# Macaron block: expert feed-forward, selective state-space layer, expert feed-forward

A Trainium2 kernel in raw Bass, and a series of changes to it. Each change is traced through the code, then its result is given.

The first block normalises 2048 token rows in `x_tok`, routes each to one of eight experts, gathers them into 23 slot tiles with indirect DMA on the Pool queue, runs the two expert matmuls on TensorE, and scatters the results to `x_rows`. Sync then reloads `x_tok` from `x_rows`. The second block runs the convolution, the softplus step size and the state recurrence, and then repeats the expert feed-forward into `out`. Rings of buffers carved from one `phase` tensor hold the working tiles of both blocks, and PSUM banks are addressed by hand. Within each block explicit semaphores order the engines: each DMA adds 16, most compute instructions that signal add 1, and `wait_scattered` counts the scatters on four `ys_stored` semaphores.

## The inputs

The reference program's inputs, by name, type and shape:

~~~text
L0_attn_x: float32 [2, 1024, 128]
L0_attn_W_in: float32 [128, 512]
L0_attn_conv_w: float32 [256, 4]
L0_attn_conv_b: float32 [256]
L0_attn_W_x: float32 [256, 96]
L0_attn_W_dt: float32 [64, 256]
L0_attn_b_dt: float32 [256]
L0_attn_A_log: float32 [256, 16]
L0_attn_D_skip: float32 [256]
L0_attn_W_out: float32 [256, 128]
L0_attn_ln_g: float32 [128]
L0_attn_ln_b: float32 [128]
L0_ffn_router_w: float32 [128, 8]
L0_ffn_router_b: float32 [8]
L0_ffn_w1: float32 [8, 128, 1024]
L0_ffn_w2: float32 [8, 512, 128]
~~~

## The kernel

This version passes the check below. Parts that the changes do not touch are left out, as marked.

~~~python
from contextlib import ExitStack
import concourse.bass as bass
from concourse import mybir
ALU = mybir.AluOpType
ACT = mybir.ActivationFunctionType
AX = mybir.AxisListType
F32 = mybir.dt.float32
BF16 = mybir.dt.bfloat16
I32 = mybir.dt.int32
U32 = mybir.dt.uint32
P = 128
EPS = 1e-5
GROUP = 4
def macaron_kernel(nc, x_in, W_in, conv_w, conv_b, W_x, W_dt, b_dt, A_log, D_skip, W_out, ln_g, ln_b,
                   router_w, router_b, w1, w2, out):
    B, L, D = x_in.shape
    N = B * L
    NT = N // P
    NG = NT // GROUP
    E = router_w.shape[1]
    F = w2.shape[1]
    FC = F // P
    DI = W_out.shape[0]
    NH = DI // P
    S = A_log.shape[1]
    TAPS = conv_w.shape[1]
    R = W_dt.shape[0]
    BC = R + 2 * S
    CH = 512
    NC = N // CH
    CPB = L // CH
    SLOT_TILES = (N + E * (P - 1)) // P
    PAD = TAPS - 1
    LOG_P = P.bit_length() - 1
    M_LOADS = 9 + 2 * NH
    RW = D + 4
    PROB, RSTD, SHIFT = D, D + 1, D + 2
    XS_RING, AHEAD, YS_RING = 10, 8, 4
    W1_RING, NORM_RING, TURN_RING, U_RING = 3, 4, 3, 3
    LAG = 2
    EARLY_EXPERTS = 5
    FULL = N // P
    BIG = float(1 << 30)
    ds = bass.ds
    assert D == P and NH == 2 and E == 8 and 2 * S == 32 and SLOT_TILES % 2 == 1
    with ExitStack() as ctx:
        def sb(name, shape, dt=F32):
            return ctx.enter_context(nc.sbuf_tensor(name, shape, dt))
        def sem(name):
            return ctx.enter_context(nc.semaphore(name))
        token_rows = nc.dram_tensor("token_rows", (N, RW), F32).ap()
        c_rows = nc.dram_tensor("c_rows", (S, N), F32).ap()
        x_rows = nc.dram_tensor("x_rows", (N, D), F32).ap()
        B_diag = nc.dram_tensor("B_diag", (B, S, 2, P * P), F32).ap()
# ... lines 55 to 80 left out
        conv_w_sb = sb("conv_w_sb", [P, NH, TAPS])
        conv_b_sb = sb("conv_b_sb", [P, NH])
        D_skip_sb = sb("D_skip_sb", [P, NH])
        D_diag = sb("D_diag", [P, NH, P])
        A_sb = sb("A_sb", [P, NH, S])
        neg_A = sb("neg_A", [P, NH * S])
        ln_g_sb = sb("ln_g_sb", [P, D])
        ln_b_sb = sb("ln_b_sb", [P, D])
        x_tok = sb("x_tok", [P, NT, RW])
        xn_tok = sb("xn_tok", [P, NT * D])
        xnT = sb("xnT", [P, N])
        stats = sb("stats", [P, NT, 6])
        mean_sum = sb("mean_sum", [P, NT])
        mean_diff = sb("mean_diff", [P, NT])
        spread = sb("spread", [P, NT])
        std = sb("std", [P, NT])
        var_sb = sb("var_sb", [P, NT])
        eps_sb = sb("eps_sb", [P, 1])
        rstd_try = sb("rstd_try", [P, NT])
        rstd_fix = sb("rstd_fix", [P, NT])
        o_sum = sb("o_sum", [P, NT])
        o_rstd = sb("o_rstd", [P, NT])
        W_mean = sb("W_mean", [P, NH])
        rstd, shift = x_tok[:, :, RSTD], x_tok[:, :, SHIFT]
        logits = sb("logits", [P, NT, E])
        top_logit = sb("top_logit", [P, NT])
# ... lines 107 to 130 left out
        H_RING, DECAY_RING, SCALED_RING = 4, 4, 2
        C_RING, HC_RING = 3, 3
        TB = L // P
        ACT_TILES, DIAG_TILES, DIAG_RING = TB - 2, 2, 4
        assert (C_RING + HC_RING + CPB) * L == E * 2 * F and CPB == B == NH == 2
        phase = sb("phase", [P, NH * B * (PAD + L) + 16 * CH])
        def carve(*shapes):
            views, at = [], 0
# ... lines 139 to 150 left out
        xs_sb, xsn_sb, xsT_sb, w1_tile, gate_sb, u_sb, ys_sb, lanes, tiles1, tiles2 = carve(
            (P, XS_RING, RW), (P, NORM_RING, D), (P, TURN_RING, P), (P, W1_RING, 2 * F), (P, 2, F), (P, U_RING, F),
            (P, YS_RING, D),
            (P, NT * P // 2), (P, NT * SLOT_TILES // 2), (P, NT * 2 * SLOT_TILES // 2))
        at_lane = lanes.bitcast(BF16).rearrange("p (i m k) -> p i m k", m=P, k=2)
        at_one = tiles1.bitcast(BF16).rearrange("p (i t k) -> p i t k", t=SLOT_TILES, k=2)
        at_tile = tiles2.bitcast(BF16).rearrange("p (a i t k) -> p a i t k", a=2, t=SLOT_TILES, k=2)
        xc_pre, _, soft_early = carve(
            (P, NH, B, PAD + L), (P, (8 + SCALED_RING) * CPB * CH - NH * B * (PAD + L)), (P, CPB, NH, CH))
        proj_sb = xnT[0:BC + 1, :].rearrange("p (c t) -> p c t", c=NC)
        H, dA, scaled_even, diag_even, scaled_odd, diag_odd = carve(
# ... lines 162 to 174 left out
        psum = ctx.enter_context(nc.psum_tensor("psum", [P, 8, 512], F32))
# ... lines 176 to 186 left out
        def norm_sems(tag):
            return {n: sem(f"{tag}_{n}") for n in (
                "var_ready", "std_ready", "shift_ready", "xn_even", "xn_odd")}
# ... lines 190 to 204 left out
        FF = [ffn_sems("ffn0", 0), ffn_sems("ffn1", 1)]
        FF[0].update({n: sem(f"ffn0_{n}") for n in ("router_psum", "router_ready")})
        M = {n: sem(f"m_{n}") for n in (
            "A_exp", "neg_A_ready", "pads_clear", "xc_psum", "z_psum", "xc_pre_ready", "silu_z_ready",
# ... lines 209 to 212 left out
            "w1_again", "W_centred", "o_squared", "o_std_ready", "o_scaled", "x_ready")}
        M["zeros_ready"], M["diag_clear"] = sem("m_zeros_ready"), sem("m_diag_clear")
        M["diag_stored"] = [sem(f"m_diag_stored{b}") for b in range(B)]
        M["diag_loaded"] = [sem(f"m_diag_loaded{r}") for r in range(DIAG_RING)]
# ... lines 217 to 219 left out
        def x_row(j):
            return x_tok[:, j, 0:D]
        def norm_variance(dve, s, src, arrives, tiles):
            for j in range(tiles.start, tiles.stop):
                if arrives and j % GROUP == 0:
                    signal, count = arrives[j // GROUP]
                    dve.wait_ge(signal, count)
                last = nc.vector.bn_stats(stats[:, j, :], src(j))
            norm_spread(dve, s, last, tiles)
# ... lines 229 to 237 left out
        def norm_shift(s, tiles):
            nc.vector.scalar_tensor_tensor(out=shift[:, tiles], in0=mean_sum[:, tiles], scalar=-0.5,
                                           in1=rstd[:, tiles], op0=ALU.mult, op1=ALU.mult
                                           ).then_inc(s["shift_ready"], 1)
# ... lines 242 to 252 left out
        ALL = slice(0, NT)
        def norm_statistics(dve, s, src, arrives):
            norm_variance(dve, s, src, arrives, ALL)
            norm_rstd(dve, s, ALL, 1)
        def normalise_vector(s, src, j):
            nc.vector.tensor_scalar(xn_tok[:, j * D:(j + 1) * D], src(j), x_tok[:, j, RSTD:RSTD + 1],
                                    x_tok[:, j, SHIFT:SHIFT + 1], ALU.mult, ALU.add).then_inc(s["xn_even"], 1)
        def normalise_scalar(s, src, j):
            nc.scalar.activation(xn_tok[:, j * D:(j + 1) * D], src(j), ACT.Identity, bias=x_tok[:, j, SHIFT:SHIFT + 1],
                                 scale=x_tok[:, j, RSTD:RSTD + 1]).then_inc(s["xn_odd"], 1)
        def deviation(act, s, tiles=ALL, turn=1):
            act.wait_ge(s["var_ready"], turn)
            nc.scalar.activation(std[:, tiles], spread[:, tiles], ACT.Sqrt, bias=eps_sb[:, 0:1], scale=1.0 / D
                                 ).then_inc(s["std_ready"], 1)
        def chain(dve, instruction):
            dve_count[0] += 1
            instruction.then_inc(dve_step, 1)
            dve.wait_ge(dve_step, dve_count[0])
        def keep_warm(count, bank):
            for _ in range(count):
                nc.tensor.matmul(psum[:, bank, 0:P], ident[:], ident[:], start=True, stop=True)
        def pool_chain(pool, instruction):
            pool_count[0] += 1
            instruction.then_inc(pool_step, 1)
            pool.wait_ge(pool_step, pool_count[0])
        by_token = "(j p) d -> p j d"
        def wait_scattered(engine, f):
            for k in range(YS_RING):
                engine.wait_ge(f["ys_stored"][k], f["ys_before"][k] + 16 * ((SLOT_TILES - 1 - k) // YS_RING + 1))
        def store_rows(sp, f):
            sp.wait_ge(f["row_ready"], 1)
            for g in range(0, NG, 2):
                store_group(nc.sync, f, g)
        def store_group(engine, f, g):
            engine.dma_start(token_rows[g * CH:(g + 1) * CH, :].rearrange(by_token, p=P),
                             x_tok[:, g * GROUP:(g + 1) * GROUP, :]).then_inc(f["row_stored"], 16)
        def ys_bank(t):
            return psum[:, 6 - t % 2, 0:D]
        def xsT_bank(t):
            return psum[:, 7 - 3 * (t % 2), 0:P]
        def ffn_gpsimd(pool, f, into):
            def gather(t):
                if t == FULL:
                    pool.wait_ge(f["token_row_ready"], 2)
                if t >= XS_RING:
                    pool.wait_ge(f["ys_ready"], t - XS_RING + 1)
                nc.gpsimd.indirect_dma_start(xs_sb[:, t % XS_RING, :], None, token_rows,
                                             bass.IndirectOffsetOnAxis(ap=token_row[:, t:t + 1], axis=0)
                                             ).then_inc(f["xs_loaded"][t % XS_RING], 16)
            def scatter(t):
                pool.wait_ge(f["ys_ready"], t + 1)
                nc.gpsimd.indirect_dma_start(into, bass.IndirectOffsetOnAxis(ap=token_row[:, t:t + 1], axis=0),
                                             ys_sb[:, t % YS_RING, :], None).then_inc(f["ys_stored"][t % YS_RING], 16)
            pool.wait_ge(f["row_stored"], 16 * NG)
            pool.wait_ge(f["token_row_ready"], 1)
            for t in range(AHEAD):
                gather(t)
            for t in range(SLOT_TILES):
                if t + AHEAD < SLOT_TILES:
                    gather(t + AHEAD)
                scatter(t)
            wait_scattered(pool, f)
        def ffn_vector(dve, f, arrives):
            dve.wait_ge(loaded_small, 32)
            dve.wait_ge(consts_ready, 1)
            dve.wait_ge(f["logits_psum"], NT)
            per_token = [P, NT, E]
            top = top_logit[:].unsqueeze(2).broadcast_to(per_token)
            chain(dve, nc.vector.tensor_tensor(logits[:], psum[:, 4, 0:NT * E].rearrange("p (j e) -> p j e", e=E),
                                               rstd.unsqueeze(2).broadcast_to(per_token), ALU.mult))
            norm_shift(f, ALL)
            chain(dve, nc.vector.tensor_tensor(logits[:], logits[:],
                                               router_b_sb[:].unsqueeze(1).broadcast_to(per_token), ALU.add))
            chain(dve, nc.vector.tensor_reduce(top_logit[:], logits[:], AX.X, ALU.max))
# ... lines 327 to 338 left out
            dve.wait_ge(f["shift_ready"], 1)
            nc.vector.tensor_scalar(x_tok[:, :, PROB], expo_sum[:], 0.5, None, ALU.mult).then_inc(f["row_ready"], 1)
            dve.wait_ge(f["prefix_psum"], 2)
            before_less_tile, of_tile = psum[:, 5, 0:E * NT], psum[:, 6, 0:E * NT]
# ... lines 343 to 352 left out
            chain(dve, nc.vector.tensor_tensor(slot_of[:], slot_of[:], chosen[:], ALU.mult))
            with nc.allow_low_precision(reason="a slot is a whole number below 4096"):
                chain(dve, nc.vector.tensor_reduce(slot[:], slot_of[:].rearrange("p e j -> p j e"), AX.X, ALU.add))
            nc.vector.tensor_scalar(slot_parts_i[:, 0, :], slot[:], LOG_P, None, ALU.arith_shift_right)
            chain(dve, nc.vector.tensor_scalar(slot_parts_i[:, 1, :], slot[:], P - 1, None, ALU.bitwise_and))
            chain(dve, nc.vector.tensor_copy(slot_parts[:], slot_parts_i[:]))
            def by_pairs(row, n):
                return row.rearrange("p (i k) -> p i k", k=2).unsqueeze(2).broadcast_to([P, row.shape[1] // 2, n, 2])
# ... lines 361 to 364 left out
            nc.vector.tensor_tensor(at_tile[:, 1], at_one[:], by_pairs(token_tile[:], SLOT_TILES),
                                    ALU.mult).then_inc(f["at_tile_ready"], 1)
            for g in range(NG):
                pairs = slice(g * GROUP // 2, (g + 1) * GROUP // 2)
                nc.vector.tensor_tensor(at_lane[:, pairs], by_pairs(slot_parts[:, 1, g * GROUP:(g + 1) * GROUP], P),
                                        lane_number[:].unsqueeze(1).broadcast_to([P, GROUP // 2, P, 2]),
                                        ALU.is_equal).then_inc(f["at_lane_ready"], 1)
            first, rest = slice(0, FULL), slice(FULL, SLOT_TILES)
            again = slice(0, SLOT_TILES - FULL)
            past = past_row[:].unsqueeze(1).broadcast_to([P, SLOT_TILES, E])
            chain(dve, nc.vector.tensor_tensor(tile_past[:], past,
# ... lines 376 to 396 left out
            def pick(t):
                e = nc.vector.value_load(tile_expert[0:1, t:t + 1], min_val=0, max_val=E - 1)
                if arrives:
                    dve.wait_ge(experts_landed, e + 1)
                if t >= W1_RING:
                    dve.wait_ge(f["h_g"], t - W1_RING + 1)
# ... lines 403 to 411 left out
            def give(t):
                dve.wait_ge(f["ys_psum"], t + 1)
                dve.wait_ge(f["xs_loaded"][t % XS_RING], f["xs_before"][t % XS_RING] + 16 * (t // XS_RING + 1))
                if t >= YS_RING:
                    dve.wait_ge(f["ys_stored"][t % YS_RING], f["ys_before"][t % YS_RING] + 16 * (t // YS_RING))
                nc.vector.scalar_tensor_tensor(out=ys_sb[:, t % YS_RING, :], in0=ys_bank(t),
                                               scalar=xs_sb[:, t % XS_RING, PROB:PROB + 1],
# ... lines 419 to 435 left out
        def ffn_scalar(act, f, centred):
# ... lines 437 to 440 left out
            for g in range(NG):
                act.wait_ge(f["xT_psum"], g + 1)
                nc.scalar.copy(xnT[:, g * CH:(g + 1) * CH], psum[:, g, :]).then_inc(f["xT_ready"], 1)
            if centred:
                act.wait_ge(consts_ready, 1)
# ... lines 446 to 453 left out
            def norm(t):
                act.wait_ge(f["xs_loaded"][t % XS_RING], f["xs_before"][t % XS_RING] + 16 * (t // XS_RING + 1))
                if t >= NORM_RING:
                    act.wait_ge(f["xsT_psum"], t - NORM_RING + 1)
# ... lines 458 to 460 left out
            def turn(t):
                act.wait_ge(f["xsT_psum"], t + 1)
                if t >= TURN_RING:
                    act.wait_ge(f["h_g"], t - TURN_RING + 1)
                nc.scalar.copy(xsT_sb[:, t % TURN_RING, :], xsT_bank(t)).then_inc(f["xsT_ready"], 1)
            def silu(t):
                act.wait_ge(f["h_a"], t + 1)
                if t >= 2:
                    act.wait_ge(f["u_ready"], t - 1)
                nc.scalar.activation(gate_sb[:, t % 2, :], psum[:, 2 * (t % 2), :], ACT.Silu).then_inc(f["gate_ready"], 1)
# ... lines 471 to 482 left out
        def ffn_tensor(pe, f, arrives):
# ... lines 484 to 496 left out
            def score(g):
# ... lines 498 to 500 left out
                for j in range(g * GROUP, (g + 1) * GROUP):
                    nc.tensor.matmul(psum[:, 4, j * E:(j + 1) * E], xnT[:, j * P:(j + 1) * P], router_c[:],
                                     start=True, stop=True).then_inc(f["logits_psum"], 1)
            turn_x(0)
            turn_x(1)
# ... lines 506 to 522 left out
            flat = chosen[:].rearrange("p e j -> p (e j)")
            nc.tensor.matmul(psum[:, 6, 0:E * NT], ones[:], flat, start=True, stop=True).then_inc(f["prefix_psum"], 1)
            nc.tensor.matmul(psum[:, 5, 0:E * NT], before_less[:], flat, start=True, stop=True).then_inc(f["prefix_psum"], 1)
            pe.wait_ge(f["at_tile_ready"], 1)
            for j in range(NT):
# ... lines 528 to 539 left out
            def turn(t):
                pe.wait_ge(f["xsn_ready"], t + 1)
                if t >= 2:
                    pe.wait_ge(f["xsT_ready"], t - 1)
                nc.tensor.transpose(xsT_bank(t), xsn_sb[:, t % NORM_RING, :], ident[:]).then_inc(f["xsT_psum"], 1)
            def hidden(t, part):
                k = t % 2
                if part == 0:
                    pe.wait_ge(f["xsT_ready"], t + 1)
                    pe.wait_ge(f["w1_ready"], t + 1)
                if t >= 2:
                    pe.wait_ge(f["u_ready" if part else "gate_ready"], t - 1)
                for c in range(FC):
                    last = nc.tensor.matmul(psum[:, 2 * k + part, c * P:(c + 1) * P],
                                            w1_tile[:, t % W1_RING, part * F + c * P:part * F + (c + 1) * P],
                                            xsT_sb[:, t % TURN_RING, :], start=True, stop=True)
                last.then_inc(f["h_g" if part else "h_a"], 1)
            def down(t):
                e = nc.tensor.value_load(tile_expert[0:1, t:t + 1], min_val=0, max_val=E - 1)
                pe.wait_ge(f["u_ready"], t + 1)
                if t >= 2:
                    pe.wait_ge(f["ys_ready"], t - 1)
                for c in range(FC):
                    last = nc.tensor.matmul(ys_bank(t), u_sb[:, t % U_RING, c * P:(c + 1) * P],
                                            w2_sb[:, ds(e * (FC * D) + c * D, D)], start=(c == 0), stop=(c == FC - 1))
                last.then_inc(f["ys_psum"], 1)
# ... lines 566 to 568 left out
                if not t:
                    turn(1)
                hidden(t, 1)
                if t + 2 < SLOT_TILES:
                    turn(t + 2)
                if t >= LAG:
                    down(t - LAG)
            hidden(SLOT_TILES - 1, 0)
            down(SLOT_TILES - 3)
            hidden(SLOT_TILES - 1, 1)
            down(SLOT_TILES - 2)
            down(SLOT_TILES - 1)
        with nc.Block() as block:
            @block.sync
            def _(sp):
                sp.dma_start(router_sb[:], router_w).then_inc(loaded_small, 16)
                sp.dma_start(router_b_sb[:], router_b.partition_broadcast(P)).then_inc(loaded_small, 16)
                for g in range(NG):
                    sp.dma_start(x_tok[:, g * GROUP:(g + 1) * GROUP, 0:D],
                                 x_in.rearrange("b l d -> (b l) d")[g * CH:(g + 1) * CH, :].rearrange(by_token, p=P)
                                 ).then_inc(loaded_x[g], 16)
                for e in range(E):
                    if e == EARLY_EXPERTS:
                        store_rows(sp, FF[0])
                        sp.wait_ge(loaded_w[0], 32 * EARLY_EXPERTS)
                        sp.sem_inc(experts_landed, EARLY_EXPERTS)
                        sp.wait_ge(xs_loaded[2], 16)
                    half = loaded_w[e >= EARLY_EXPERTS]
                    sp.dma_start(w1_sb[:, e * 2 * F:(e + 1) * 2 * F], w1[e]).then_inc(half, 16)
                    sp.dma_start(w2_sb[:, e * FC * D:(e + 1) * FC * D].rearrange("p (c d) -> p c d", c=FC),
                                 w2[e].rearrange("(c p) d -> p c d", p=P)).then_inc(half, 16)
                sp.wait_ge(loaded_w[1], 32 * (E - EARLY_EXPERTS))
                sp.sem_inc(experts_landed, E - EARLY_EXPERTS)
                for dst, src in (
                        (W_in_sb[:], W_in), (W_dt_sb[0:R, :], W_dt), (W_dt_sb[BC:BC + 1, :], b_dt.unsqueeze(0)),
                        (W_out_sb[:], W_out.rearrange("(h p) d -> p h d", p=P)),
                        (W_x_sb[:], W_x.rearrange("(h p) r -> p h r", p=P)),
                        (conv_w_sb[:], conv_w.rearrange("(h p) k -> p h k", p=P)),
                        (A_sb[:], A_log.rearrange("(h p) s -> p h s", p=P)),
                        *((t[:, h:h + 1], v[h * P:(h + 1) * P].unsqueeze(1)) for h in range(NH)
                          for t, v in ((conv_b_sb, conv_b), (D_skip_sb, D_skip))),
                        (ln_g_sb[:], ln_g.partition_broadcast(P)), (ln_b_sb[:], ln_b.partition_broadcast(P))):
                    sp.dma_start(dst, src).then_inc(loaded_m, 16)
                sp.wait_ge(M["zeros_ready"], 1)
                for b in range(B):
                    for half in range(2):
                        states = slice(half * S // 2, (half + 1) * S // 2)
                        sp.dma_start(B_diag[b, states].rearrange("s j (p n) -> (s j p) n", p=P).rearrange(
                            "(p r) n -> p (r n)", p=P), dt[:, 0, :]).then_inc(M["diag_clear"], 16)
                wait_scattered(sp, FF[0])
                for g in range(NG):
                    sp.dma_start(x_tok[:, g * GROUP:(g + 1) * GROUP, 0:D],
                                 x_rows[g * CH:(g + 1) * CH, :].rearrange(by_token, p=P)
                                 ).then_inc(x_back[g], 16)
            @block.gpsimd
            def _(pool):
                pool_chain(pool, nc.gpsimd.memset(ident[:], 0.0))
                nc.gpsimd.affine_select(out=ident[:], in_=ident[:], compare_op=ALU.not_equal, fill=1.0, base=0,
                                        pattern=[[-1, P]], channel_multiplier=1).then_inc(ident_ready, 1)
                pool.wait_ge(ident_ready, 1)
                nc.gpsimd.tensor_scalar(centre[:], ident[:], -1.0 / D, None, ALU.add).then_inc(centre_ready, 1)
                nc.gpsimd.memset(x_tok[:, :, SHIFT + 1:RW], 0.0)
                nc.gpsimd.memset(eps_sb[:], EPS)
                pool_chain(pool, nc.gpsimd.memset(ones[:], 1.0))
                pool_chain(pool, nc.gpsimd.affine_select(out=earlier[:], in_=ones[:], compare_op=ALU.is_ge,
                                                         fill=0.0, base=-1, pattern=[[1, P]],
                                                         channel_multiplier=-1))
                pool_chain(pool, nc.gpsimd.tensor_tensor(before_less[:], earlier[:], ones[:], ALU.subtract))
                nc.gpsimd.iota(expert_iota_i[:], [[0, NT], [1, E]], base=0, channel_multiplier=0)
                nc.gpsimd.iota(tile_base_i[:], [[P, SLOT_TILES]], base=0, channel_multiplier=0)
                lane_number_i = dt[:, 1, 0:2 * P].bitcast(I32).rearrange("p (m k) -> p m k", k=2)
                tile_number_i = dt[:, 0, 0:2 * SLOT_TILES].bitcast(I32).rearrange("p (t k) -> p t k", k=2)
                nc.gpsimd.iota(lane_number_i, [[1, P], [0, 2]], base=0, channel_multiplier=0)
                nc.gpsimd.iota(tile_number_i, [[1, SLOT_TILES], [0, 2]], base=0, channel_multiplier=0)
                nc.gpsimd.iota(token_tile_i[:], [[P, NT]], base=0, channel_multiplier=0)
                pool_chain(pool, nc.gpsimd.iota(partition_i[:], [[0, 1]], base=0, channel_multiplier=1))
                nc.gpsimd.tensor_copy(lane_number[:], lane_number_i)
                nc.gpsimd.tensor_copy(tile_number[:], tile_number_i)
                nc.gpsimd.tensor_copy(tile_base[:], tile_base_i[:])
                nc.gpsimd.tensor_copy(token_tile[:], token_tile_i[:])
                nc.gpsimd.tensor_copy(partition[:], partition_i[:])
                pool_chain(pool, nc.gpsimd.tensor_copy(expert_eighth[:], expert_iota_i[:]))
                nc.gpsimd.tensor_scalar(expert_eighth[:], expert_eighth[:], 1.0 / E, None, ALU.mult)
                nc.gpsimd.memset(minus_big[:], -BIG)
                pool_chain(pool, nc.gpsimd.memset(scan_keep[:], 1.0))
                nc.gpsimd.memset(scan_keep[:, :, 0:1], 0.0).then_inc(consts_ready, 1)
                nc.gpsimd.memset(dt[:, 0, :], 0.0).then_inc(M["zeros_ready"], 1)
                ffn_gpsimd(pool, FF[0], x_rows)
            @block.vector
            def _(dve):
                landed = [(loaded_x[g], 16) for g in range(NG)]
                norm_statistics(dve, FF[0], x_row, landed)
                ffn_vector(dve, FF[0], landed)
            @block.scalar
            def _(act):
                ffn_scalar(act, FF[0], True)
            @block.tensor
            def _(pe):
                pe.wait_ge(ident_ready, 1)
                keep_warm(8, 4)
                ffn_tensor(pe, FF[0], loaded_x)
        chunk = [slice(c * CH, (c + 1) * CH) for c in range(NC)]
        batch = [slice(b * L, (b + 1) * L) for b in range(B)]
        def two_banks(at):
            return psum[:, at:at + 2, :].rearrange("p k t -> p (k t)")
        SLOTS = 2
        dBx_bank = [two_banks(2 * (1 - slot)) for slot in range(SLOTS)]
        Y_AT = 2 * SLOTS
# ... lines 677 to 679 left out
        O_PARTS = [(0, GROUP), (GROUP, GROUP), (2 * GROUP, GROUP), (3 * GROUP, 2), (NT - 2, 2)]
        def o_rows(j, count=1):
            bank = Y_AT + 1 if j >= NT - 2 else j // GROUP
            return psum[:, bank, j % GROUP * D:(j % GROUP + count) * D]
        SKIP_BEHIND = range(8, 8 + 2 * TB, 2)
        LAST = 2
        UNITS = [(b, s, h) for b in range(B) for s in range(S) for h in range(NH)]
        PAIRS = [(b, s) for b in range(B) for s in range(S)]
        K = len(UNITS)
        KB = K // B
        def centre_W_out(dve):
            chain(dve, nc.vector.tensor_reduce(W_mean[:], W_out_sb[:], AX.X, ALU.add))
            chain(dve, nc.vector.tensor_scalar(W_mean[:], W_mean[:], 1.0 / D, None, ALU.mult))
            nc.vector.tensor_tensor(W_out_sb[:], W_out_sb[:], W_mean[:].unsqueeze(2).broadcast_to([P, NH, D]),
                                    ALU.subtract).then_inc(M["W_centred"], 1)
        EARLY_STATES = 3
        def diagonal(b, states, t):
            first = B_diag[b, states.start, t, 0:1]
            return bass.AP(first.tensor, first.offset, [[P + 1, P], [2 * P * P, states.stop - states.start], [1, 1]])
        def recurrence_sync(sp):
            def store_C(b):
                for c in range(b * CPB, (b + 1) * CPB):
                    sp.wait_ge(M["bc_ready"], c + 1)
                    sp.dma_start(c_rows[:, chunk[c]], proj_sb[R + S:BC, c, :]).then_inc(M["c_stored"][b], 16)
            def store_diagonals(b, states):
                sp.wait_ge(M["B_cols_ready"], b + 1)
                for t in range(DIAG_TILES):
                    sp.dma_start(diagonal(b, states, t), B_cols[:, b * TB + ACT_TILES + t, states],
                                 allow_slow_non_contiguous=True).then_inc(M["diag_stored"][b], 16)
            def load_diagonals(j):
                b, s = PAIRS[j]
                stores = 1 if b or s < EARLY_STATES else 2
                sp.wait_ge(M["diag_stored"][b], 16 * DIAG_TILES * stores)
                if j == 2:
                    sp.wait_ge(M["dtxT_psum"], CPB)
                if j >= DIAG_RING:
                    sp.wait_ge(M["dBx_psum"], NH * (j - DIAG_RING + 1))
                sp.dma_start(diag[j % DIAG_RING], B_diag[b, s].rearrange("j (p n) -> p j n", p=P)
                             ).then_inc(M["diag_loaded"][j % DIAG_RING], 16)
            store_C(0)
            sp.wait_ge(M["diag_clear"], 16 * 2 * B)
            store_diagonals(0, slice(0, EARLY_STATES))
            store_C(1)
            for j, (b, s) in enumerate(PAIRS):
                if j == EARLY_STATES:
                    store_diagonals(0, slice(EARLY_STATES, S))
                    store_diagonals(1, slice(0, S))
                load_diagonals(j)
                if s == 0:
                    sp.wait_ge(M["c_stored"][b], 16 * CPB)
                if j >= C_RING:
                    sp.wait_ge(M["hC_ready"], NH * (j - C_RING + 1))
                sp.dma_start(C_sb[:, j % C_RING, :], c_rows[s, batch[b]].partition_broadcast(P)
                             ).then_inc(M["C_loaded"][j % C_RING], 16)
            sp.wait_ge(M["hC_last"], LAST)
            sp.wait_ge(M["summed"], K)
            for e in range(E):
                sp.dma_start(w1_sb[:, e * 2 * F:(e + 1) * 2 * F], w1[e]).then_inc(M["w1_again"], 16)
        def recurrence_gpsimd(pool):
# ... lines 739 to 747 left out
            for b in range(B):
                rows = x_tok[:, batch_tiles[b], 0:D]
                nc.gpsimd.tensor_tensor(rows, rows, ln_b_sb[:].unsqueeze(1).broadcast_to([P, TB, D]),
                                        ALU.add).then_inc(M["x_plus_b"], 1)
            pool.wait_ge(M["x_plus_b"], B)
        def soft(c):
            return soft_early[:, c] if c < CPB else soft_late[:, c - CPB]
        def rounded(c):
            nc.vector.wait_ge(M["soft_exp_ready"], c + 1)
            nc.vector.tensor_scalar(log_err[:, c], soft(c), 1.0, -1.0, ALU.add, ALU.add).then_inc(M["round_ready"], 1)
        def lifted(c):
            nc.scalar.wait_ge(M["soft_exp_ready"], c + 1)
            nc.scalar.activation(log_err[:, c], soft(c), ACT.Identity, bias=1.0).then_inc(M["lifted"], 1)
        def times_x(engine, c):
            engine.tensor_tensor(soft(c), dt[:, :, chunk[c]], xc[:, :, chunk[c]], ALU.mult
                                    ).then_inc(M["dtx_ready"], 1)
        def exponential(c):
            nc.scalar.wait_ge(M["soft_abs_ready"], c + 1)
            nc.scalar.activation(soft(c), soft(c), ACT.Exp, scale=-1.0).then_inc(M["soft_exp_ready"], 1)
        def logarithm(c):
            nc.scalar.wait_ge(M["soft_exp_ready"], c + 1)
            nc.scalar.activation(dt[:, :, chunk[c]], soft(c), ACT.Ln, bias=1.0).then_inc(M["soft_ln_ready"], 1)
        def hold_turned(c, turned):
            nc.scalar.wait_ge(M["dtxT_psum"], c + 1)
            nc.scalar.copy(dtxT[:, c * GROUP:(c + 1) * GROUP, :].rearrange("p j m -> p (j m)"), turned
                           ).then_inc(M["dtxT_ready"], 1)
        def hold_B(b, turned):
            nc.scalar.wait_ge(M["B_cols_psum"], b + 1)
            nc.scalar.copy(B_cols[:, b * TB:(b + 1) * TB, :],
                           turned[:, 0:TB * 2 * S].rearrange("p (j r) -> p j r", r=2 * S)[:, :, 0:S]
                           ).then_inc(M["B_cols_ready"], 1)
        def turn_B(b, turned):
            nc.tensor.wait_ge(M["bc_ready"], CPB * (b + 1))
            for j in range(TB):
                c, q = divmod(b * TB + j, GROUP)
                last = nc.tensor.transpose(turned[:, j * 2 * S:(j + 1) * 2 * S],
                                           proj_sb[R:BC, c, q * P:(q + 1) * P], ident[R:BC, R:BC])
            last.then_inc(M["B_cols_psum"], 1)
        def turn_dtx(c, turned):
            nc.tensor.wait_ge(M["dtx_ready"], c + 1)
            for j in range(GROUP):
                for h in range(NH):
                    at = (j * NH + h) * P
                    last = nc.tensor.transpose(turned[:, at:at + P], soft(c)[:, h, j * P:(j + 1) * P], ident[:])
            last.then_inc(M["dtxT_psum"], 1)
        def recurrence_vector(dve):
            def gate(g):
                b, q = divmod(g, CPB)
                dve.wait_ge(M["summed"], KB * (b + 1))
                rows = silu_z[:, g * GROUP:(g + 1) * GROUP, :].rearrange("p j m -> p (j m)")
                nc.vector.tensor_tensor(rows, y_bank[q], rows, ALU.mult).then_inc(M["yz_ready"], 1)
# ... lines 799 to 846 left out
            def row_stats(tiles):
                for j in tiles:
                    dve.wait_ge(M["x_ready"], j + 1)
                    last = nc.vector.bn_stats(stats[:, j, :], x_row(j))
                return last
# ... lines 852 to 886 left out
            def hold_yzT(g):
                act.wait_ge(M["yzT_psum"], g + 1)
                nc.scalar.copy(yzT[:, :, chunk[g]].rearrange("p h (j t) -> p j h t", t=P),
                               yzT_bank[g].rearrange("p (j h t) -> p j h t", j=GROUP, h=NH)
                               ).then_inc(M["yzT_ready"], 1)
            def squares(part):
                first, count = O_PARTS[part]
                act.wait_ge(M["o_psum"], part + 1)
                for j in range(first, first + count):
                    nc.scalar.activation(dt[:, 0, j * D:(j + 1) * D], o_rows(j), ACT.Square,
                                         accum_out=o_sum[:, j:j + 1]).then_inc(M["o_squared"], 1)
            def o_deviation(b):
                act.wait_ge(M["o_squared"], TB * (b + 1))
                nc.scalar.activation(std[:, batch_tiles[b]], o_sum[:, batch_tiles[b]], ACT.Sqrt, bias=eps_sb[:, 0:1],
                                     scale=1.0 / D).then_inc(M["o_std_ready"], 1)
# ... lines 902 to 931 left out
        def recurrence_tensor(pe):
# ... lines 933 to 952 left out
            def y_at(t, h):
                return psum[:, Y_AT + t // 2, (t % 2) * NH * P + h * P:(t % 2) * NH * P + (h + 1) * P]
# ... lines 955 to 966 left out
            def skip(b, t):
                for h in range(NH):
                    nc.tensor.matmul(y_at(t, h), xc[:, h, b * L + t * P:b * L + (t + 1) * P], D_diag[:, h, :],
                                     start=False, stop=False)
# ... lines 971 to 1028 left out
            project(1)
            turn_yz(2)
            turn_yz(3)
            project(2)
            project(3)
            ffn_tensor(pe, FF[1], None)
        v_banks = [psum[:, 2 * ((c + 1) % NC):2 * ((c + 1) % NC) + NH, :] for c in range(NC)]
        B_bank = [psum[:, 1, :], psum[:, 2, :]]
        turned_bank = [v_banks[c].rearrange("p h t -> p (h t)") for c in (0, 1, 2, 1)]
        XN_VECTOR, XN_SCALAR = (0, 2, 3, 5, 7), (1, 4, 6)
        HALF = NT // B
        batch_tiles = [slice(b * HALF, (b + 1) * HALF) for b in range(B)]
        with nc.Block() as block:
            @block.sync
            def _(sp):
                recurrence_sync(sp)
                store_rows(sp, FF[1])
                wait_scattered(sp, FF[1])
            @block.gpsimd
            def _(pool):
                nc.gpsimd.memset(W_dt_sb[R:BC, :], 0.0).then_inc(M["pads_clear"], 1)
                pool.wait_ge(M["pads_clear"], 1)
                nc.gpsimd.memset(xc_pre[:, :, :, 0:PAD], 0.0).then_inc(M["pads_clear"], 1)
                pool.wait_ge(M["pads_clear"], 2)
                pool.wait_ge(M["z_psum"], NC)
                nc.gpsimd.memset(proj_sb[BC:BC + 1, :, :], 1.0).then_inc(M["pads_clear"], 1)
                pool.wait_ge(M["pads_clear"], 3)
                for c in range(CPB, NC):
                    pool.wait_ge(M["dt_ready"], c + 1)
                    times_x(nc.gpsimd, c)
                recurrence_gpsimd(pool)
                ffn_gpsimd(pool, FF[1], out.rearrange("b l d -> (b l) d"))
            @block.vector
            def _(dve):
                dve.wait_ge(loaded_m, 16 * M_LOADS)
                centre_W_out(dve)
                landed = [(x_back[g], 16) for g in range(NG)]
                norm_variance(dve, M["norm"], x_row, landed, batch_tiles[0])
                norm_rstd(dve, M["norm"], batch_tiles[0], 1)
# ... lines 1068 to 1075 left out
                for c in range(NC):
                    b, q = divmod(c, CPB)
                    for tap in range(TAPS):
                        for h in range(NH):
                            shifted = xc_pre[:, h, b, q * CH + tap:q * CH + tap + CH]
                            w = conv_w_sb[:, h, tap:tap + 1]
                            if tap == 0:
# ... lines 1083 to 1091 left out
                def error(c):
                    dve.wait_ge(M["round_ready"], c + 1)
                    nc.vector.tensor_tensor(log_err[:, c], soft(c), log_err[:, c], ALU.subtract
                                            ).then_inc(M["dve_err_ready"], 1)
                def error_below(c):
                    dve.wait_ge(M["lifted"], c - CPB + 1)
                    nc.vector.scalar_tensor_tensor(out=log_err[:, c], in0=log_err[:, c], scalar=-1.0, in1=soft(c),
                                                   op0=ALU.add, op1=ALU.subtract).then_inc(M["dve_err_ready"], 1)
                def give_back(c):
                    dve.wait_ge(M["soft_ln_ready"], c + 1)
                    dve.wait_ge(M["dve_err_ready"], c + 1)
                    nc.vector.tensor_tensor(dt[:, :, chunk[c]], dt[:, :, chunk[c]], log_err[:, c],
                                            ALU.add if c < CPB else ALU.subtract).then_inc(M["dve_log_ready"], 1)
                def delta(c):
                    dve.wait_ge(M["dve_log_ready"], c + 1)
                    nc.vector.scalar_tensor_tensor(out=dt[:, :, chunk[c]], in0=v_banks[c], scalar=0.0,
                                                   in1=dt[:, :, chunk[c]], op0=ALU.max, op1=ALU.add
                                                   ).then_inc(M["dt_ready"], 1)
                for h in range(NH):
# ... lines 1111 to 1131 left out
            def _(act):
                act.wait_ge(loaded_m, 16 * M_LOADS)
                def evacuate(g):
                    act.wait_ge(M["norm"]["xnT_psum"], g + 1)
                    nc.scalar.copy(xnT[:, g * CH:(g + 1) * CH], psum[:, NG + g, :]).then_inc(M["norm"]["xnT_ready"], 1)
                def hold(c, halves=1):
                    b, q = divmod(c, CPB)
# ... lines 1139 to 1144 left out
                def silu_gate(c):
                    act.wait_ge(M["z_psum"], c + 1)
                    nc.scalar.activation(silu_z[:, c * GROUP:(c + 1) * GROUP, :].rearrange("p j m -> p (j m)"),
                                         two_banks(NG + 2 * (c % 2)),
                                         ACT.Silu).then_inc(M["silu_z_ready"], 1)
                def silu_conv(c):
                    act.wait_ge(M["conv_step"], NH * TAPS * (c + 1))
                    nc.scalar.activation(xc[:, :, chunk[c]], xc[:, :, chunk[c]], ACT.Silu).then_inc(M["xc_ready"], 1)
                def ranks(c):
                    act.wait_ge(M["proj_psum"], c + 1)
                    nc.scalar.copy(proj_sb[0:BC, c, :], psum[0:BC, c % 2, :]).then_inc(M["bc_ready"], 1)
                def magnitude(c):
                    act.wait_ge(M["v_psum"], c + 1)
                    nc.scalar.activation(soft(c), v_banks[c], ACT.Abs).then_inc(M["soft_abs_ready"], 1)
# ... lines 1159 to 1208 left out
            def _(pe):
# ... lines 1210 to 1219 left out
                def inner(c):
# ... lines 1221 to 1223 left out
                    for h in range(NH):
                        nc.tensor.matmul(psum[:, 2 * (c % 2) + h, :], W_in_sb[:, h * P:(h + 1) * P],
                                         xnT[:, chunk[c]], start=True, stop=True).then_inc(M["xc_psum"], 1)
                def gates(c):
                    pe.wait_ge(M["norm"]["xnT_ready"], max(c, 1 + 2 * (c % 2)) + 1)
# ... lines 1229 to 1283 left out
_NAMES = ["attn_x", "attn_W_in", "attn_conv_w", "attn_conv_b", "attn_W_x", "attn_W_dt", "attn_b_dt", "attn_A_log",
          "attn_D_skip", "attn_W_out", "attn_ln_g", "attn_ln_b", "ffn_router_w", "ffn_router_b", "ffn_w1", "ffn_w2"]
def kernel(**inputs):
# ... lines 1287 to 1291 left out
    for name in _NAMES:
        a = np.ascontiguousarray(inputs["L0_" + name])
        arrays[name] = a
        args.append(nc.dram_tensor(name, a.shape, mybir.dt.from_np(a.dtype), kind="ExternalInput").ap())
    shape = inputs["L0_attn_x"].shape
    args.append(nc.dram_tensor("out", shape, F32, kind="ExternalOutput").ap())
# ... lines 1298 to 1301 left out
~~~

## The check

Each version is built for the chip and then run in the instruction-level simulator with its race detector on. The run must end, and the outputs must be finite and agree with the reference within bounds. A version can fail by a data race (a PSUM bank conflict among them), a semaphore race, a deadlock, NaN or inf, wrong values, a read of memory that it has not written, or a refusal by the build. The simulator fills memory that was never written with NaN and refuses most reads of bytes that still belong to an earlier tile.

## Change 1, to the kernel above

~~~diff
--- before.py
+++ after.py
@@ -39,6 +39,7 @@
     W1_RING, NORM_RING, TURN_RING, U_RING = 3, 4, 3, 3
     LAG = 2
     EARLY_EXPERTS = 5
+    LATE_BEHIND = (2, 5, 8)
     FULL = N // P
     BIG = float(1 << 30)
     ds = bass.ds
@@ -276,9 +277,9 @@
             instruction.then_inc(pool_step, 1)
             pool.wait_ge(pool_step, pool_count[0])
         by_token = "(j p) d -> p j d"
-        def wait_scattered(engine, f):
+        def wait_scattered(sp, f):
             for k in range(YS_RING):
-                engine.wait_ge(f["ys_stored"][k], f["ys_before"][k] + 16 * ((SLOT_TILES - 1 - k) // YS_RING + 1))
+                sp.wait_ge(f["ys_stored"][k], f["ys_before"][k] + 16 * ((SLOT_TILES - 1 - k) // YS_RING + 1))
         def store_rows(sp, f):
             sp.wait_ge(f["row_ready"], 1)
             for g in range(0, NG, 2):
@@ -311,7 +312,6 @@
                 if t + AHEAD < SLOT_TILES:
                     gather(t + AHEAD)
                 scatter(t)
-            wait_scattered(pool, f)
         def ffn_vector(dve, f, arrives):
             dve.wait_ge(loaded_small, 32)
             dve.wait_ge(consts_ready, 1)
@@ -578,7 +578,7 @@
             hidden(SLOT_TILES - 1, 1)
             down(SLOT_TILES - 2)
             down(SLOT_TILES - 1)
-        with nc.Block() as block:
+        with nc.Block(no_gpsimd_drain=True) as block:
             @block.sync
             def _(sp):
                 sp.dma_start(router_sb[:], router_w).then_inc(loaded_small, 16)
@@ -592,13 +592,17 @@
                         store_rows(sp, FF[0])
                         sp.wait_ge(loaded_w[0], 32 * EARLY_EXPERTS)
                         sp.sem_inc(experts_landed, EARLY_EXPERTS)
-                        sp.wait_ge(xs_loaded[2], 16)
+                    if e > EARLY_EXPERTS:
+                        sp.wait_ge(loaded_w[1], 32 * (e - EARLY_EXPERTS))
+                        sp.sem_inc(experts_landed, 1)
+                    if e >= EARLY_EXPERTS:
+                        sp.wait_ge(xs_loaded[LATE_BEHIND[e - EARLY_EXPERTS]], 16)
                     half = loaded_w[e >= EARLY_EXPERTS]
                     sp.dma_start(w1_sb[:, e * 2 * F:(e + 1) * 2 * F], w1[e]).then_inc(half, 16)
                     sp.dma_start(w2_sb[:, e * FC * D:(e + 1) * FC * D].rearrange("p (c d) -> p c d", c=FC),
                                  w2[e].rearrange("(c p) d -> p c d", p=P)).then_inc(half, 16)
                 sp.wait_ge(loaded_w[1], 32 * (E - EARLY_EXPERTS))
-                sp.sem_inc(experts_landed, E - EARLY_EXPERTS)
+                sp.sem_inc(experts_landed, 1)
                 for dst, src in (
                         (W_in_sb[:], W_in), (W_dt_sb[0:R, :], W_dt), (W_dt_sb[BC:BC + 1, :], b_dt.unsqueeze(0)),
                         (W_out_sb[:], W_out.rearrange("(h p) d -> p h d", p=P)),
@@ -609,12 +613,6 @@
                           for t, v in ((conv_b_sb, conv_b), (D_skip_sb, D_skip))),
                         (ln_g_sb[:], ln_g.partition_broadcast(P)), (ln_b_sb[:], ln_b.partition_broadcast(P))):
                     sp.dma_start(dst, src).then_inc(loaded_m, 16)
-                sp.wait_ge(M["zeros_ready"], 1)
-                for b in range(B):
-                    for half in range(2):
-                        states = slice(half * S // 2, (half + 1) * S // 2)
-                        sp.dma_start(B_diag[b, states].rearrange("s j (p n) -> (s j p) n", p=P).rearrange(
-                            "(p r) n -> p (r n)", p=P), dt[:, 0, :]).then_inc(M["diag_clear"], 16)
                 wait_scattered(sp, FF[0])
                 for g in range(NG):
                     sp.dma_start(x_tok[:, g * GROUP:(g + 1) * GROUP, 0:D],
@@ -766,6 +764,8 @@
             nc.scalar.activation(soft(c), soft(c), ACT.Exp, scale=-1.0).then_inc(M["soft_exp_ready"], 1)
         def logarithm(c):
             nc.scalar.wait_ge(M["soft_exp_ready"], c + 1)
+            if c == 0:
+                nc.scalar.wait_ge(M["diag_clear"], 16 * 2 * B)
             nc.scalar.activation(dt[:, :, chunk[c]], soft(c), ACT.Ln, bias=1.0).then_inc(M["soft_ln_ready"], 1)
         def hold_turned(c, turned):
             nc.scalar.wait_ge(M["dtxT_psum"], c + 1)
@@ -1038,9 +1038,15 @@
         XN_VECTOR, XN_SCALAR = (0, 2, 3, 5, 7), (1, 4, 6)
         HALF = NT // B
         batch_tiles = [slice(b * HALF, (b + 1) * HALF) for b in range(B)]
-        with nc.Block() as block:
+        with nc.Block(no_gpsimd_drain=True) as block:
             @block.sync
             def _(sp):
+                sp.wait_ge(M["zeros_ready"], 1)
+                for b in range(B):
+                    for half in range(2):
+                        states = slice(half * S // 2, (half + 1) * S // 2)
+                        sp.dma_start(B_diag[b, states].rearrange("s j (p n) -> (s j p) n", p=P).rearrange(
+                            "(p r) n -> p (r n)", p=P), dt[:, 0, :]).then_inc(M["diag_clear"], 16)
                 recurrence_sync(sp)
                 store_rows(sp, FF[1])
                 wait_scattered(sp, FF[1])
~~~

The change drops the Pool queue's `wait_scattered`, sets `no_gpsimd_drain=True` on both blocks, staggers the late expert loads, and moves the `diag_clear` stores into the second block. Two things are to be checked: whether every `diag_clear` store reads the zeros in `dt[:, 0, :]` before anything overwrites them, and whether sync's waits on `ys_stored` order all scatters before their buffers are reused.

The zeros in `dt[:, 0, :]` come from the Pool memset that raises `zeros_ready`. Sync waits for it in the second block and issues four stores of 16 each. The first `ACT.Ln` into `dt` waits for `16 * 2 * B` = 64, so the stores read zeros. `wait_scattered(sp, FF[0])` asks for 6, 6, 6 and 5 scatters, all 23, before sync leaves the first block. Both places hold.

The Pool queue decides. The memset of `scan_keep` raises `consts_ready`; `ffn_vector` waits for it, and `ys_ready` carries that order back to Pool. The next memset, of `dt`, raises `zeros_ready`, whose wait now stands on sync in the second block, and the drain is off.

Pool then opens that block with `memset(W_dt_sb[R:BC, :], 0.0)`. Its 32 rows begin at row `R`, not at row 0 as those of `dt` do, so a Q7 core may write partitions that another core zeroes in `dt`. The Trainium skill ("GPSIMD Engine Reference") says consecutive Pool instructions are no barrier between cores. Two cores may write the same sixteen partitions with no wait between them, a hazard the race detector refuses.

Verdict: it fails with a data race.

Result: the version failed with a data race.

~~~text
RaceCondition: Serialization hazard (Pool instruction with Q7 core 4 writing SBUF partitions 64-79 then Pool instruction with Q7 core 0 writing SBUF partitions 64-79): the earlier instruction is Pool instruction #30 and engine Pool is only synchronized with Pool instructions through #29 when the current instruction issues; two Q7 cores both reading, or both writing, the same 16 SBUF partitions at the same time can corrupt data and hang the Pool engine (seen on trn2 hardware). Make the Pool engine wait for the earlier instruction's completion before it issues the current one.
Earlier instruction:
I-145 :  PL Memset out=[dt.float32@dt_set:[[4096, 128], [1, 2048]]] mode=Const constant=0  update:S[m_zeros_ready]++1
Current instruction:
[cut]
~~~

## Change 2, to the kernel above

~~~diff
--- before.py
+++ after.py
@@ -276,9 +276,9 @@
             instruction.then_inc(pool_step, 1)
             pool.wait_ge(pool_step, pool_count[0])
         by_token = "(j p) d -> p j d"
-        def wait_scattered(engine, f):
+        def wait_scattered(sp, f):
             for k in range(YS_RING):
-                engine.wait_ge(f["ys_stored"][k], f["ys_before"][k] + 16 * ((SLOT_TILES - 1 - k) // YS_RING + 1))
+                sp.wait_ge(f["ys_stored"][k], f["ys_before"][k] + 16 * ((SLOT_TILES - 1 - k) // YS_RING + 1))
         def store_rows(sp, f):
             sp.wait_ge(f["row_ready"], 1)
             for g in range(0, NG, 2):
@@ -311,7 +311,6 @@
                 if t + AHEAD < SLOT_TILES:
                     gather(t + AHEAD)
                 scatter(t)
-            wait_scattered(pool, f)
         def ffn_vector(dve, f, arrives):
             dve.wait_ge(loaded_small, 32)
             dve.wait_ge(consts_ready, 1)
@@ -615,11 +614,6 @@
                         states = slice(half * S // 2, (half + 1) * S // 2)
                         sp.dma_start(B_diag[b, states].rearrange("s j (p n) -> (s j p) n", p=P).rearrange(
                             "(p r) n -> p (r n)", p=P), dt[:, 0, :]).then_inc(M["diag_clear"], 16)
-                wait_scattered(sp, FF[0])
-                for g in range(NG):
-                    sp.dma_start(x_tok[:, g * GROUP:(g + 1) * GROUP, 0:D],
-                                 x_rows[g * CH:(g + 1) * CH, :].rearrange(by_token, p=P)
-                                 ).then_inc(x_back[g], 16)
             @block.gpsimd
             def _(pool):
                 pool_chain(pool, nc.gpsimd.memset(ident[:], 0.0))
@@ -1038,9 +1032,14 @@
         XN_VECTOR, XN_SCALAR = (0, 2, 3, 5, 7), (1, 4, 6)
         HALF = NT // B
         batch_tiles = [slice(b * HALF, (b + 1) * HALF) for b in range(B)]
-        with nc.Block() as block:
+        with nc.Block(no_gpsimd_drain=True) as block:
             @block.sync
             def _(sp):
+                wait_scattered(sp, FF[0])
+                for g in range(NG):
+                    sp.dma_start(x_tok[:, g * GROUP:(g + 1) * GROUP, 0:D],
+                                 x_rows[g * CH:(g + 1) * CH, :].rearrange(by_token, p=P)
+                                 ).then_inc(x_back[g], 16)
                 recurrence_sync(sp)
                 store_rows(sp, FF[1])
                 wait_scattered(sp, FF[1])
~~~

The change drops the Pool queue's `wait_scattered`, moves sync's wait and the reload of `x_tok` into the second block, and sets `no_gpsimd_drain=True` there. Two things are to be checked: whether nothing in the second block overwrites `ys_sb` or `token_row` while a scatter still reads them, and whether every reader of the reloaded `x_tok` is ordered behind `x_back`.

`ys_sb` is carved from `phase` behind six shapes. With L = 1024 and F = 512 these take 1320 + 512 + 384 + 3072 + 1024 + 1536 = 7848 elements. Pool's early memset touches only the pads of `xc_pre`, inside the first 4 * (PAD + 1024) elements. Later contents of `phase` are computed from the normalised rows, and `token_row` is next written by the routing of `FF[1]`. Both stand behind `x_back`, whose loads sync issues only after `wait_scattered(sp, FF[0])` has counted 6 + 6 + 6 + 5 = 23 scatters. So the scatters have read first.

`landed` pairs each `x_back[g]` with 16, and one load per group raises it by 16. `norm_variance` waits for that before the first `bn_stats` of a group, and the normalising instructions need the statistics made from it. Pool's in-place add of `ln_b_sb` follows `dt_ready` of the last chunk, itself computed from normalised rows.

The old rows were stored before: Pool waits for `row_stored` at `16 * NG` before gathering. The first block keeps its drain, and in the second sync's `wait_scattered(sp, FF[1])` covers the final scatters.

Verdict: it passes the check.

Result: the version passed the check.

## Change 3, on top of change 2

~~~diff
--- before.py
+++ after.py
@@ -39,6 +39,7 @@
     W1_RING, NORM_RING, TURN_RING, U_RING = 3, 4, 3, 3
     LAG = 2
     EARLY_EXPERTS = 5
+    LATE_BEHIND = (2, 5, 8)
     FULL = N // P
     BIG = float(1 << 30)
     ds = bass.ds
@@ -577,7 +578,7 @@
             hidden(SLOT_TILES - 1, 1)
             down(SLOT_TILES - 2)
             down(SLOT_TILES - 1)
-        with nc.Block() as block:
+        with nc.Block(no_gpsimd_drain=True) as block:
             @block.sync
             def _(sp):
                 sp.dma_start(router_sb[:], router_w).then_inc(loaded_small, 16)
@@ -591,13 +592,17 @@
                         store_rows(sp, FF[0])
                         sp.wait_ge(loaded_w[0], 32 * EARLY_EXPERTS)
                         sp.sem_inc(experts_landed, EARLY_EXPERTS)
-                        sp.wait_ge(xs_loaded[2], 16)
+                    if e > EARLY_EXPERTS:
+                        sp.wait_ge(loaded_w[1], 32 * (e - EARLY_EXPERTS))
+                        sp.sem_inc(experts_landed, 1)
+                    if e >= EARLY_EXPERTS:
+                        sp.wait_ge(xs_loaded[LATE_BEHIND[e - EARLY_EXPERTS]], 16)
                     half = loaded_w[e >= EARLY_EXPERTS]
                     sp.dma_start(w1_sb[:, e * 2 * F:(e + 1) * 2 * F], w1[e]).then_inc(half, 16)
                     sp.dma_start(w2_sb[:, e * FC * D:(e + 1) * FC * D].rearrange("p (c d) -> p c d", c=FC),
                                  w2[e].rearrange("(c p) d -> p c d", p=P)).then_inc(half, 16)
                 sp.wait_ge(loaded_w[1], 32 * (E - EARLY_EXPERTS))
-                sp.sem_inc(experts_landed, E - EARLY_EXPERTS)
+                sp.sem_inc(experts_landed, 1)
                 for dst, src in (
                         (W_in_sb[:], W_in), (W_dt_sb[0:R, :], W_dt), (W_dt_sb[BC:BC + 1, :], b_dt.unsqueeze(0)),
                         (W_out_sb[:], W_out.rearrange("(h p) d -> p h d", p=P)),
@@ -608,12 +613,11 @@
                           for t, v in ((conv_b_sb, conv_b), (D_skip_sb, D_skip))),
                         (ln_g_sb[:], ln_g.partition_broadcast(P)), (ln_b_sb[:], ln_b.partition_broadcast(P))):
                     sp.dma_start(dst, src).then_inc(loaded_m, 16)
-                sp.wait_ge(M["zeros_ready"], 1)
-                for b in range(B):
-                    for half in range(2):
-                        states = slice(half * S // 2, (half + 1) * S // 2)
-                        sp.dma_start(B_diag[b, states].rearrange("s j (p n) -> (s j p) n", p=P).rearrange(
-                            "(p r) n -> p (r n)", p=P), dt[:, 0, :]).then_inc(M["diag_clear"], 16)
+                wait_scattered(sp, FF[0])
+                for g in range(NG):
+                    sp.dma_start(x_tok[:, g * GROUP:(g + 1) * GROUP, 0:D],
+                                 x_rows[g * CH:(g + 1) * CH, :].rearrange(by_token, p=P)
+                                 ).then_inc(x_back[g], 16)
             @block.gpsimd
             def _(pool):
                 pool_chain(pool, nc.gpsimd.memset(ident[:], 0.0))
@@ -760,6 +764,8 @@
             nc.scalar.activation(soft(c), soft(c), ACT.Exp, scale=-1.0).then_inc(M["soft_exp_ready"], 1)
         def logarithm(c):
             nc.scalar.wait_ge(M["soft_exp_ready"], c + 1)
+            if c == 0:
+                nc.scalar.wait_ge(M["diag_clear"], 16 * 2 * B)
             nc.scalar.activation(dt[:, :, chunk[c]], soft(c), ACT.Ln, bias=1.0).then_inc(M["soft_ln_ready"], 1)
         def hold_turned(c, turned):
             nc.scalar.wait_ge(M["dtxT_psum"], c + 1)
@@ -1035,16 +1041,18 @@
         with nc.Block(no_gpsimd_drain=True) as block:
             @block.sync
             def _(sp):
-                wait_scattered(sp, FF[0])
-                for g in range(NG):
-                    sp.dma_start(x_tok[:, g * GROUP:(g + 1) * GROUP, 0:D],
-                                 x_rows[g * CH:(g + 1) * CH, :].rearrange(by_token, p=P)
-                                 ).then_inc(x_back[g], 16)
+                sp.wait_ge(M["zeros_ready"], 1)
+                for b in range(B):
+                    for half in range(2):
+                        states = slice(half * S // 2, (half + 1) * S // 2)
+                        sp.dma_start(B_diag[b, states].rearrange("s j (p n) -> (s j p) n", p=P).rearrange(
+                            "(p r) n -> p (r n)", p=P), dt[:, 0, :]).then_inc(M["diag_clear"], 16)
                 recurrence_sync(sp)
                 store_rows(sp, FF[1])
                 wait_scattered(sp, FF[1])
             @block.gpsimd
             def _(pool):
+                pool.wait_ge(M["zeros_ready"], 1)
                 nc.gpsimd.memset(W_dt_sb[R:BC, :], 0.0).then_inc(M["pads_clear"], 1)
                 pool.wait_ge(M["pads_clear"], 1)
                 nc.gpsimd.memset(xc_pre[:, :, :, 0:PAD], 0.0).then_inc(M["pads_clear"], 1)
~~~

The change returns the `x_tok` reload to the first block, moves the `diag_clear` stores to the second, staggers the late expert loads, and sets `no_gpsimd_drain=True` on the first block. Two things are to be checked: whether `experts_landed` counts each expert only after its weights land and reaches `E`, and whether `dt[:, 0, :]` stays zero until the `diag_clear` stores have read it.

Sync adds `EARLY_EXPERTS` = 5 to `experts_landed` after `loaded_w[0]` reaches 160, ten loads of 16. At `e` = 6 it waits for 32 on `loaded_w[1]`, when only expert 5's two loads have been issued there, and adds 1. At `e` = 7 it waits for 64, and after the loop for 96, adding 1 each time. Each count means whole weights, and the sum is 5 + 1 + 1 + 1 = 8 = `E`. The waits on `xs_loaded` 2, 5 and 8 close no circle: gathers 0 to 7 come first, and gather 8, below `XS_RING` = 10, precedes `scatter(0)` and needs no `ys_ready`.

Pool zeroes `dt[:, 0, :]` after its iota scratch there has been copied out. Sync waits for `zeros_ready` and issues four stores, 64 on `diag_clear`. `logarithm(0)` waits for 64 before its `ACT.Ln` writes `dt`; later ones follow on ACT's in-order queue. `give_back` waits for `soft_ln_ready`, and `delta` for `dve_log_ready`.

With the drain off, `pool.wait_ge(M["zeros_ready"], 1)` holds the `W_dt_sb` memset behind the `dt` memset. `wait_scattered` precedes the reload.

Verdict: it passes the check.

Result: the version passed the check.

## Change 4, on top of change 2

~~~diff
--- before.py
+++ after.py
@@ -577,7 +577,7 @@
             hidden(SLOT_TILES - 1, 1)
             down(SLOT_TILES - 2)
             down(SLOT_TILES - 1)
-        with nc.Block() as block:
+        with nc.Block(no_gpsimd_drain=True) as block:
             @block.sync
             def _(sp):
                 sp.dma_start(router_sb[:], router_w).then_inc(loaded_small, 16)
@@ -597,7 +597,7 @@
                     sp.dma_start(w2_sb[:, e * FC * D:(e + 1) * FC * D].rearrange("p (c d) -> p c d", c=FC),
                                  w2[e].rearrange("(c p) d -> p c d", p=P)).then_inc(half, 16)
                 sp.wait_ge(loaded_w[1], 32 * (E - EARLY_EXPERTS))
-                sp.sem_inc(experts_landed, E - EARLY_EXPERTS)
+                sp.sem_inc(experts_landed, 1)
                 for dst, src in (
                         (W_in_sb[:], W_in), (W_dt_sb[0:R, :], W_dt), (W_dt_sb[BC:BC + 1, :], b_dt.unsqueeze(0)),
                         (W_out_sb[:], W_out.rearrange("(h p) d -> p h d", p=P)),
~~~

The change sets `no_gpsimd_drain=True` on the first block and makes the last `sem_inc` of `experts_landed` add 1 in place of `E - EARLY_EXPERTS`. Two things are to be checked: whether `experts_landed` reaches `e + 1` for every expert that `pick` may wait for, and whether scatters still in flight at the block's end keep `ys_sb` and `token_row` intact until they have read them.

`experts_landed` receives `EARLY_EXPERTS` = 5 once `loaded_w[0]` reaches 160. The three late experts are loaded without an increment between them. After `loaded_w[1]` reaches 96 sync adds 1, so the semaphore ends at 6. `pick` waits for `e + 1`: expert 5 needs 6 and passes, expert 6 needs 7, expert 7 needs 8. Those two counts are never reached although the weights have landed.

At the first slot tile of expert 6 DVE stops in `pick`. Without `w1_ready` for that tile, PE stops in `hidden`, so `h_a` stays short and ACT stops in `silu`. DVE never reaches the next `give`, `ys_ready` stops, and Pool stops at the `ys_ready` wait in `scatter`. Sync has passed its last increment and stands at the block's end, where it needs the others. No engine can go on.

For scatters in flight, the second block's `wait_scattered(sp, FF[0])` counts 6 + 6 + 6 + 5 = 23 before the reload that raises `x_back`. That order would keep `ys_sb` and `token_row` intact, but no engine enters that block.

Verdict: it deadlocks.

Result: the version deadlocked.

~~~text
DeadlockException: Deadlock detected!
simulate(): machine quiescent with 5 timeline(s) still parked — deadlock:
  Core 0: DVE is stuck at I-800 (EventSemaphore, just before kernel.py:402): experts_landed (Sem107) is 6 and must be >= 7. Everything found on this core that adds to it has run; SP I-81 (EventSemaphore, just before kernel.py:610) is the last in program order.
  Core 0: ACT is stuck at I-1223 (EventSemaphore, just before kernel.py:469): ffn0_h_a (Sem153) is 14 and must be >= 15. PE I-2102 (Matmult, kernel.py:552) would add 1, but comes 4 instructions after I-2098, where PE is stuck; 8 more instructions would add to it.
[cut]
~~~
